# A change to a kernel

A Trainium2 kernel in raw Bass. Each change is traced through the code before it is run; then its result is given, and at the end why.

## The inputs

From the reference program:

~~~python
kernel_name = 'mk_decoder_preln_d1_seqx_r8_9c7a1d'
~~~

The reference program's inputs, by name, type and shape:

~~~text
x: float32 [4, 512, 128]
ctx_768: float32 [4, 32, 96]
L0_attn_W_q: float32 [128, 128]
L0_attn_W_dkv: float32 [128, 32]
L0_attn_W_uk: float32 [32, 128]
L0_attn_W_uv: float32 [32, 128]
L0_attn_W_o: float32 [128, 128]
L0_attn_ln_gamma: float32 [32]
L0_attn_ln_beta: float32 [32]
L0_xattn_Wq: float32 [128, 512]
L0_xattn_Wk: float32 [96, 512]
L0_xattn_Wv: float32 [96, 512]
L0_xattn_Wo: float32 [512, 128]
L0_xattn_bo: float32 [128]
L0_ffn_w_gate: float32 [352, 128]
L0_ffn_w_up: float32 [352, 128]
L0_ffn_w_down: float32 [128, 352]
~~~

## The kernel

This version passes the check below. Parts that the changes do not touch are left out, as marked.

~~~python
import concourse.bass as bass
from concourse import mybir
from contextlib import ExitStack
B, S, DM = 4, 512, 128
P = 128
NT = S // P
H, HD = 16, 8
LAT = 32
NG, GH = 4, 4
XH, XD, XK, CW = 8, 64, 32, 96
XI = XH * XD
FF = 352
BLK = 16
# ... lines 14 to 20 stand in the diff
XSCALE = float(XD) ** -0.5
ROUND = 1.5 * 2.0 ** 22
BIT_DOWN = 1.0 - 2.0 ** -24
NEG = -1.0e30
SPLIT = 6 * HD
Q_PARTS = [(0, 3), (0, 2), (0, 1)]
K_PARTS = [(0, 0, 0), (1, 1), (2,)]
OFF = [0, 512, 1024, 896]
# ... lines 29 to 37 stand in the diff
SCORE_STEPS = [0, 1, 3, 5, 6, 8]
MASK_STEPS = [4, 9]
HALF = 64
TWO_MINUS_ONES = -(1.0 + 0xBF80 * 2.0 ** -23)
MAX_PARTS, MAX_ROWS = 6, 7
WHEN = {"stats": (0, 0), "rstd": (0, 0), "xn": (0, 2), "xnT": (0, 3), "lat": (0, 4), "lat_stats": (0, 8),
# ... lines 44 to 52 left out
def value_work(n, u, steps):
    work = []
# ... lines 55 to 61 left out
def decoder_layer(nc, x, ctx_768, L0_attn_W_q, L0_attn_W_dkv, L0_attn_W_uk, L0_attn_W_uv, L0_attn_W_o,
# ... lines 63 to 65 left out
    ALU, ACT, AX = mybir.AluOpType, mybir.ActivationFunctionType, mybir.AxisListType
    parts_dram = nc.dram_tensor("parts_dram", (2, 6, H * HD, S), bf16).ap()
    ctx = ExitStack()
    with ctx:
        def sb(name, shape, dt=f32):
            return ctx.enter_context(nc.sbuf_tensor(name, shape, dt))
        def pb(name, cols=512, dt=f32):
            return ctx.enter_context(nc.psum_tensor(name, [P, cols], dt))
# ... lines 74 to 90 left out
        def late(shape):
            return carve("late", shape)
        def sem(name):
            return ctx.enter_context(nc.semaphore(name))
# ... lines 95 to 100 left out
        wo = sb("wo", [P, DM])
        gamma = sb("gamma", [LAT, 1])
        beta = sb("beta", [LAT, 1])
        bo = sb("bo", [P, DM])
# ... lines 105 to 118 left out
        wqk = sb("wqk", [P, B, XH, XK])
        vwo = sb("vwo", [P, 2, B, DM])
        wscale = sb("wscale", [P, WALL // BLK])
        wrecip = sb("wrecip", [P, WALL // BLK])
        wguT = sb("wguT", [P, 2, FF])
        wdT = sb("wdT", [P, 3, DM])
        ident = sb("ident", [P, P])
# ... lines 126 to 130 left out
        xin = sb("xin", [P, B, NT, DM])
# ... lines 132 to 154 left out
        oT = sb("oT", [P, G2, S])
        rsum = sb("rsum", [P, G2, NT * GH])
# ... lines 157 to 181 stand in the diff
        normx = late([P, R, DM])
        expx = late([P, R, DM])
        dqx = late([P, R, DM])
        dqxT = late([P, R, P])
        tanh = late([P, R, FF])
        gated = late([P, R, FF])
        hid = late([P, R, FF])
        scaleh = sb("scaleh", [P, R, FFB])
        reciph = sb("reciph", [P, R, FFB])
        dqhT = late([P, R, 3 * P])
# ... lines 192 to 204 stand in the diff
            parts_stored0 parts_stored1 q_half0 q_half1 k_half0 k_half1
            mx_mm rmax_d nhigh_d nlow_d nrows_mm nrows_d nrows_placed st_mm probs_d masked_d pv_mm oT_d
            oTT_mm rsum_d att_d attT_mm attT_d o_mm x1_d stats2_d mv2_d var2_d rstd2_d xn2_d x1b_d xn2T_mm xn2T_d
            sim_mm xmax_d xsh_d xexp_d xden_d xrden_d xprob_d xprobT_mm xprobT_d xo_mm x2_d
            stats3_d mv3_d var3_d rstd3_d xn3_d maxx_d scalex_d recipx_d normx_d clampx_d expx_d sumx_d roundx_d dqx_d
            dqxT_mm dqxT_d gate_mm tanh_d gated_d up_mm hid_d maxh_d scaleh_d reciph_d normh_d clamph_d exph_d
# ... lines 211 to 217 stand in the diff
                eng.nop(nofuse=True)
            elif value > 0:
                eng.wait_ge(s[name], value)
        def blocks(ap):
            return ap.rearrange("p (a c) -> p a c", c=BLK)
        def spread(ap, n):
            return ap.unsqueeze(2).to_broadcast([P, ap.shape[1], n])
# ... lines 225 to 234 left out
        def part_low(eng, ops, b, side):
            n = 2 * b + side
            wait(eng, "mid_d", n + 1)
            ops.tensor_tensor(parts[:, side, 2, :], rest[:, side, :], parts[:, side, 1, :], ALU.subtract)\
                .then_inc(s["low_d"], 1)
        block = ctx.enter_context(nc.Block())
        def in_range(k):
# ... lines 242 to 253 stand in the diff
                sp.dma_start(xin[:, b, :, :], x[b].rearrange("(t p) n -> p t n", p=P)).then_inc(x_loaded[b], 16)
            def store_parts(b, side):
                wait(sp, "low_d", 2 * b + side + 1)
                for half in range(2):
                    wait(sp, ("q_half", "k_half")[side] + str(half), 32 * b)
                at = 0
                for n, lot in enumerate((Q_PARTS, K_PARTS)[side]):
                    width = 3 - n
                    dst = parts_dram[side, at:at + width].rearrange("a p n -> p a n")
                    if side == 0:
                        src = parts[:, side, 0:width, :]
                    else:
                        src = parts[:, side, n:n + 1, :].to_broadcast([P, width, S])
                    sp.dma_start(dst, src).then_inc(s["parts_stored" + str(side)], 16)
                    at += width
            def load_stacks(b, half):
                wait(sp, "st_mm", 6 * (NG * b - 2 + 2 * half))
                if b == 0:
                    wait(sp, "ones_ready", 2)
                for side, stack in ((0, qs), (1, ks)):
                    wait(sp, "parts_stored" + str(side), 48 * (b + 1))
                    src = parts_dram[side].rearrange("a (d h) n -> (a d) h n", h=H)
# ... lines 276 to 279 left out
            def place_max(n):
                wait(sp, "nrows_d", n + 1)
                c = GH // 2 * (n % NG)
                for r in range(2):
                    sp.dma_start(qs[HALF * r + SPLIT:HALF * r + SPLIT + 2, c:c + GH // 2, :],
# ... lines 285 to 292 stand in the diff
            sp.wait_ge(s["zeros_ready"], 1)
            sp.dma_start(wuk_in[0:LAT, :], L0_attn_W_uk).then_inc(s["attn_w_loaded"], 16)
            sp.dma_start(wuv[0:LAT, :], L0_attn_W_uv).then_inc(s["attn_w_loaded"], 16)
            for dst, src in ((context[:, :], ctx_768.rearrange("b k c -> (b k) c")), (xwq[:, :], L0_xattn_Wq),
# ... lines 297 to 299 left out
                sp.dma_start(dst, src).then_inc(s["xattn_w_loaded"], 16)
# ... lines 301 to 304 left out
            for at, src in ((0, L0_ffn_w_gate), (3 * P, L0_ffn_w_up)):
                sp.dma_start(wraw[:, at:at + 2 * P].rearrange("p (c k) -> p c k", c=2),
                             src[0:2 * P].rearrange("(c p) k -> p c k", p=P)).then_inc(s["ffn_w_loaded"], 16)
                sp.dma_start(wraw[0:FF - 2 * P, at + 2 * P:at + 3 * P], src[2 * P:FF]).then_inc(s["ffn_w_loaded"], 16)
            sp.dma_start(wraw[:, 6 * P:WALL], L0_ffn_w_down).then_inc(s["ffn_w_loaded"], 16)
            for b in range(1, B):
# ... lines 311 to 318 stand in the diff
                if in_range(n + 1):
                    place_max(n + 1)
                if g == 1 and 0 <= b < B - 1:
# ... lines 322 to 329 stand in the diff
            g.memset(wuk_in[:, :], 0.0)
            g.memset(wuv[:, :], 0.0)
            g.memset(wraw[:, :], 0.0).then_inc(s["zeros_ready"], 1)
            g.memset(halfneg[:, :], -0.5)
            g.memset(ident[:, :], 0.0)
            g.memset(identb[:, :], 0.0)
            g.memset(causal[:, :], 0.0).then_inc(s["consts_ready"], 1)
            pool.wait_ge(s["consts_ready"], 1)
# ... lines 338 to 342 left out
            g.memset(latT[:, :], 0.0).then_inc(s["consts_ready"], 1)
            def rstd_of(mv, var, rstd, name, sl, n):
                wait(pool, "mv" + name, n + 1)
# ... lines 346 to 351 stand in the diff
                    m = probs[n % 2][:, 2 * pair:2 * pair + 2, OFF[j]:OFF[j] + P]
# ... lines 353 to 397 stand in the diff
                if (g_, u) == WHEN["lat_rstd"]:
                    rstd_of(mvl, varl, rstdl, "l_d", slice(0, NT), b)
# ... lines 400 to 411 left out
            def set_up(n, u):
                if (n, u) == (0, 6):
                    pool.wait_ge(s["w_recip"], 1)
                    g.tensor_tensor(blocks(wnorm[:, :]), blocks(wraw[:, :]), spread(wrecip[:, :], BLK), ALU.mult)\
                        .then_inc(s["w_norm"], 1)
                if (n, u) == (1, 2):
                    finish_fp4(wnorm[:, :], wexp[:, :], wscale[:, :], wraw[:, :], "w_sum", "w_round", "w_dq", 0)
            project(0, *WHEN["rstd"])
            project(0, *WHEN["lat_rstd"])
# ... lines 421 to 433 stand in the diff
                        set_up(n, u)
                    if in_range(n) and u in MASK_STEPS:
                        mask_probs(n, MASK_STEPS.index(u))
        @block.scalar
        def _(act):
            def copy(dst, src, scale=1.0):
                return nc.scalar.activation(dst, src, ACT.Copy, scale=scale)
            for dst, src in ((gamma[:, :], L0_attn_ln_gamma.rearrange("(p a) -> p a", a=1)),
                             (beta[:, :], L0_attn_ln_beta.rearrange("(p a) -> p a", a=1)),
                             (cos[:, :], rope_cos), (sin[:, :], rope_sin), (wo[:, :], L0_attn_W_o)):
                act.dma_start(dst, src).then_inc(s["attn_w_loaded"], 16)
# ... lines 445 to 453 left out
            def project(b, g, u):
# ... lines 455 to 462 left out
                if (g, u) == WHEN["latT"]:
                    act.wait_ge(s["latT_mm"], b + 1)
                    wait(act, "v_mm", b)
                    nc.scalar.activation(latT[0:LAT, :], misc[0][0:LAT, :], ACT.Identity, bias=beta[:, :],
                                         scale=gamma[:, :]).then_inc(s["latT_d"], 1)
# ... lines 468 to 486 left out
            def set_up(step):
# ... lines 488 to 491 left out
                elif step in (1, 2):
                    src = m[:, :].rearrange("p (c k) -> p c k", c=XI // P)
                    dst = (kx, vx)[step - 1]
# ... lines 495 to 507 left out
                else:
                    copy(wdT[:, 0:2, :], m[:, 0:2 * P].rearrange("p (c n) -> p c n", c=2))
                    copy(wdT[0:FF - 2 * P, 2, :], m[0:FF - 2 * P, 2 * P:3 * P]).then_inc(s["set_evac"], 1)
# ... lines 511 to 519 left out
            def max_rows(n):
                act.wait_ge(s["nrows_mm"], n + 1)
                wait(act, "nrows_placed", 32 * n)
                copy(nrows[:, :], banks[MX_BANK + 2][0:2 * GH, 0:S // 2].bitcast(bf16)).then_inc(s["nrows_d"], 1)
            def values_out(n):
# ... lines 525 to 568 stand in the diff
            copy(ks[HALF + 32:P, :, :].rearrange("p c n -> p (c n)"),
                 halfneg[HALF + 32:P, 0:1].to_broadcast([32, H // 2 * S]), 2.0).then_inc(s["ones_ready"], 1)
            act.wait_ge(s["attn_w_loaded"], 16 * 9)
            act.wait_ge(s["consts_ready"], 2)
            for name in ("xnT", "lat", "swap0", "latT", "high0", "swap1", "mid0", "high1", "mid1"):
                project(0, *WHEN[name])
# ... lines 575 to 581 stand in the diff
                    if u == MAX_ROWS and in_range(n + 1):
# ... lines 583 to 590 stand in the diff
                        values_in(b)
                    if (n, u) in SET_UP:
                        if SET_UP.index((n, u)) == 1:
                            act.wait_ge(s["cross_ready"], 1)
                        set_up(SET_UP.index((n, u)))
# ... lines 596 to 598 left out
        def _(dve):
            v = nc.vector
            def row_stats(src, stats, mv, name, tiles, n, places=None):
                for t, at in zip(tiles, places or tiles):
                    last = v.bn_stats(stats[:, t, :], src[:, at, :])
                last.then_inc(s["stats" + name], 1)
                wait(dve, "stats" + name, n + 1)
                for t in tiles:
                    last = v.bn_aggr(mv[:, t, :], stats[:, t, :])
                last.then_inc(s["mv" + name], 1)
            def norm_rows(src, dst, mv, rstd, name, tiles, n, done, places=None):
                wait(dve, "rstd" + name, n + 1)
                for t, at in zip(tiles, places or tiles):
                    last = v.tensor_scalar(dst[:, t, :], src[:, at, :], mv[:, t, 0:1], rstd[:, t:t + 1],
                                           ALU.subtract, ALU.mult)
                last.then_inc(s[done], 1)
            def block_scale(src, scale, recip, max_name, scale_name, recip_name, n):
                v.tensor_reduce(scale, blocks(src), axis=AX.X, op=ALU.max, apply_absolute_value=True)\
                    .then_inc(s[max_name], 1)
                wait(dve, max_name, n + 1)
                v.tensor_scalar(scale, scale, 1.0 / 6.0, 1e-12, ALU.mult, ALU.max).then_inc(s[scale_name], 1)
                wait(dve, scale_name, n + 1)
                v.reciprocal(recip, scale).then_inc(s[recip_name], 1)
            def round_fp4(norm, expo, norm_name, exp_name, clamp_name, sum_name, n):
                wait(dve, norm_name, n + 1)
                v.tensor_scalar(expo.bitcast(i32), norm.bitcast(i32), 0x7F800000, None, ALU.bitwise_and)\
                    .then_inc(s[exp_name], 1)
                wait(dve, exp_name, n + 1)
                v.tensor_scalar(expo, expo, 1.0, ROUND, ALU.max, ALU.mult).then_inc(s[clamp_name], 1)
                wait(dve, clamp_name, n + 1)
                v.scalar_tensor_tensor(norm, norm, BIT_DOWN, expo, ALU.mult, ALU.add).then_inc(s[sum_name], 1)
# ... lines 630 to 669 left out
            def max_unit(n, m):
# ... lines 671 to 676 left out
                for e in range(k):
                    last = v.tensor_tensor_reduce(out=summed[:, m % 2, e * w:(e + 1) * w],
                                                  in0=mxp[m % 3][:, e * w:(e + 1) * w], in1=causal[:, S - w:S],
                                                  scale=1.0, scalar=NEG, op0=ALU.add, op1=ALU.max,
# ... lines 681 to 689 left out
            def normalise(n):
                b, g = n // NG, n % NG
                dve.wait_ge(s["oTT_mm"], n + 1)
                o = pvp[:, :].rearrange("p (t h c) -> p t h c", t=NT, c=32)
# ... lines 694 to 770 stand in the diff
            project(0, *WHEN["xn"])
            v.memset(va[:, :, :, :], 0.0).then_inc(s["va_ready"], 1)
            dve.wait_ge(s["va_ready"], 1)
            v.memset(va[:, :, :, HD:HD + 1], 1.0).then_inc(s["va_ready"], 1)
            dve.wait_ge(s["attn_w_loaded"], 16 * 9)
# ... lines 776 to 787 left out
                max_unit(0, m)
# ... lines 789 to 795 stand in the diff
                    if u == MAX_PARTS and in_range(n + 1):
# ... lines 797 to 804 stand in the diff
                        set_up(n, u)
# ... lines 806 to 809 left out
        def _(pe):
            mm, tr = nc.tensor.matmul, nc.tensor.transpose
            reader = [None, None] + 2 * [("probs_d", 6 * NSLOT)] + 4 * [None]
            def claim(bank, name, count):
                if reader[bank]:
                    wait(pe, *reader[bank])
                reader[bank] = (name, count)
                return banks[bank]
# ... lines 818 to 911 left out
            def score_unit(n, u):
# ... lines 913 to 917 left out
                for j, at in (((0, 0),), ((1, 0), (3, 384)), ((2, 0),))[k]:
                    for r in range(2):
                        rows = slice(HALF * r, HALF * r + SPLIT + 2)
# ... lines 921 to 923 left out
            def values(n, j):
                if j == 0:
                    pe.wait_ge(s["masked_d"], 2 * (n + 1))
                    pe.wait_ge(s["va_d"], n // NG + 1)
# ... lines 928 to 934 left out
            def values_turned(n):
                pe.wait_ge(s["oT_d"], n + 1)
                m = claim(PV_BANK, "att_d", n + 1)
# ... lines 938 to 1006 stand in the diff
            pe.wait_ge(s["attn_w_loaded"], 16 * 9)
# ... lines 1008 to 1013 left out
                max_pair(0, p)
# ... lines 1015 to 1021 stand in the diff
                    if in_range(n) and u in SCORE_STEPS:
# ... lines 1023 to 1030 stand in the diff
                        values_in(b)
                    if (n, u) in SET_UP:
                        set_up(SET_UP.index((n, u)))
# ... lines 1034 to 1044 left out
def rope_tables():
# ... lines 1046 to 1049 left out
    rows = np.arange(H * HD) // H % half
    sign = np.where(np.arange(H * HD) < H * half, -1, 1).astype(np.float32)[:, None]
    return np.cos(angles).astype(np.float32)[rows], sign * np.sin(angles).astype(np.float32)[rows]
def kernel(**inputs):
# ... lines 1054 to 1060 left out
    for name, a in [(n, inputs[n]) for n in _INS] + [("rope_cos", cos), ("rope_sin", sin)]:
        a = _np.ascontiguousarray(a)
        arrays[f"in_{name}"] = a
        args[name] = nc.dram_tensor(f"in_{name}", a.shape, _mybir.dt.from_np(a.dtype), kind="ExternalInput").ap()
    args["out0"] = nc.dram_tensor("out_0", (B, S, DM), _mybir.dt.float32, kind="ExternalOutput").ap()
# ... lines 1066 to 1068 left out
~~~

## The check

Each version is built for the chip and then run in the instruction-level simulator with its race detector on. The run must end, and the outputs must be finite and agree with the reference within bounds. A version can fail by a data race, a semaphore race, a deadlock, NaN or inf, wrong values, a read of memory that it has not written, or a refusal by the build. The simulator fills memory that was never written with NaN and refuses most reads of bytes that still belong to an earlier tile.

## Change 1, to the kernel above

~~~diff
--- before.py
+++ after.py
@@ -14,7 +14,6 @@
 FFB = FF // BLK
 WALL = 3 * P + 3 * P + FF
 R = 4
-RX = R + 1
 G2 = 2
 EPS = 1e-5
 SCALE = float(HD) ** -0.5
@@ -29,9 +28,11 @@
 MX_BANK, PV_BANK = 4, 7
 NSLOT = B * NG
 STAGGER = 2
+ROW_STEPS = 37
 LEAD = 6
-LAST = (B - 1) * NT
-SPACE = 2 * RX * P + R * (9 * P + 4 * XH * XK + 3 * FF + 3 * P)
+NTWO = B * NT // 2
+LAST = NTWO - 2
+SPACE = R * (11 * P + 4 * XH * XK + 3 * FF + 3 * P)
 MAX_STEPS = [((0, 3),), ((0, 4),), ((0, 5), (0, 6)), ((0, 7), (0, 8)), ((0, 9),), ((0, 10), (0, 11)), (), ((1, 0),),
              ((1, 1),), ((1, 2),)]
 PAIR_STEPS = [((0, 2),), (), ((0, 3),), ((0, 4),), ((0, 5),), (), (), ((1, 0),), ((1, 1),), ()]
@@ -157,25 +158,27 @@
         att = sb("att", [P, G2, NT, H, HD])
         attT = late([P, R, P])
         x1 = late([P, R, DM])
-        x1b = late([P, RX, DM])
+        x1b = late([P, R, DM])
         stats2 = sb("stats2", [P, R, 6])
         mv2 = sb("mv2", [P, R, 2])
         var2 = sb("var2", [P, R])
         rstd2 = sb("rstd2", [P, R])
+        shift2 = sb("shift2", [P, R])
         xn2 = late([P, R, DM])
         xn2T = late([P, R, P])
         xmax = sb("xmax", [P, R, XH])
-        xsh = late([P, R, XH, XK])
-        xexp = late([P, R, XH, XK])
+        xsh = late([P, R * XH, XK])
+        xexp = late([P, R * XH, XK])
         xden = sb("xden", [P, R, XH])
         xrden = sb("xrden", [P, R, XH])
         xprob = late([P, R, XH * XK])
         xprobT = late([P, R, 2 * P])
-        x2 = late([P, RX, DM])
+        x2 = late([P, R, DM])
         stats3 = sb("stats3", [P, R, 6])
         mv3 = sb("mv3", [P, R, 2])
         var3 = sb("var3", [P, R])
         rstd3 = sb("rstd3", [P, R])
+        shift3 = sb("shift3", [P, R])
         xn3 = late([P, R, DM])
         scalex = sb("scalex", [P, R, DM // BLK])
         recipx = sb("recipx", [P, R, DM // BLK])
@@ -192,13 +195,23 @@
         outr = sb("outr", [P, NT, DM])
         st2 = pb("st2", 1024)
         stp = [st2[:, 0:512], st2[:, 512:1024]]
-        mxp = [pb(f"mxp{i}") for i in range(3)]
+        mx3 = pb("mx3", 1536)
+        mxp = [mx3[:, 512 * i:512 * i + 512] for i in range(3)]
         pvp = pb("pvp")
-        misc = [pb(f"misc{i}") for i in range(2)]
+        misc2 = pb("misc2", 1024)
+        misc = [misc2[:, 0:512], misc2[:, 512:1024]]
         banks = misc + stp + mxp + [pvp]
         def bank_of(k, side):
-            return side if k < LAST else 2 + k % NT
-        names = """va_ready consts_ready ones_ready cross_ready zeros_ready attn_w_loaded ffn_w_loaded xattn_w_loaded
+            return side + (0 if k < LAST else 2 * (k - LAST + 1))
+        def two_banks(k, cols):
+            wide = misc2 if k < LAST else (st2, mx3)[k - LAST]
+            return wide[:, 0:1024].rearrange("p (i c) -> p i c", i=2)[:, :, 0:cols]
+        def rows_of(k):
+            q = 2 * (k % 2)
+            return k // 2, q, slice(q, q + 2)
+        def flat(ap):
+            return ap.rearrange("p a n -> p (a n)")
+        names = """moved2_d moved3_d shift2_d shift3_d va_ready consts_ready ones_ready cross_ready zeros_ready attn_w_loaded ffn_w_loaded xattn_w_loaded
             w_sorted w_max w_scale w_recip w_norm w_clamp w_exp w_sum w_round w_dq w_tr w_evac
             set_mm set_evac stats1_d mv1_d var1_d rstd1_d xn_d xnT_mm xnT_d lat_mm lat_d statsl_d mvl_d varl_d
             rstdl_d latn_d latT_mm latT_d rope_mm cos_d swapped_d turned_d roped_d high_d rest_d mid_d low_d v_mm va_d
@@ -211,7 +224,7 @@
             sumh_d roundh_d dqh_d dqhT_mm dqhT_d down_mm outr_d""".split()
         s = {n: sem(n) for n in names}
         x_loaded = [sem(f"x_loaded{b}") for b in range(B)]
-        stored = [sem(f"stored{t}") for t in range(NT)]
+        stored = [sem(f"stored{i}") for i in range(2)]
         def wait(eng, name, value):
             if not isinstance(value, int):
                 eng.wait_ge(s[name], value)
@@ -242,12 +255,12 @@
             return 0 <= k < NSLOT
         def row_work(n, u):
             work = []
-            for k in range(B * NT):
-                first = 10 * (k + 5) if k < LAST else 10 * (LAST + 5) - LEAD + STAGGER * (k - LAST)
+            for k in range(NTWO):
+                first = 10 * (NG * (k // 2) + 5) + 20 * (k % 2) if k < LAST else 10 * (NSLOT + 1) - LEAD + STAGGER * (k - LAST)
                 at = 10 * n + u - first
-                if 0 <= at < 40:
-                    work.append(("abcd"[at // 10], k, at % 10))
-            return sorted(work, key=lambda w: ("dcab".index(w[0]), w[1]))
+                if 0 <= at < ROW_STEPS:
+                    work.append((k, at))
+            return work
         @block.sync
         def _(sp):
             def load_x(b):
@@ -285,8 +298,9 @@
                                  nrows[GH * r:GH * r + GH, :]).then_inc(s["nrows_placed"], 16)
             def store(k):
                 wait(sp, "outr_d", k + 1)
-                b, t = k // NT, k % NT
-                sp.dma_start(out0[b, t * P:(t + 1) * P, :], outr[:, t, :]).then_inc(stored[t], 16)
+                b, q, two = rows_of(k)
+                sp.dma_start(out0[b, q * P:(q + 2) * P, :].rearrange("(t p) n -> p t n", p=P), outr[:, two, :])\
+                    .then_inc(stored[k % 2], 16)
             load_x(0)
             sp.dma_start(wdkv[:, :], L0_attn_W_dkv).then_inc(s["attn_w_loaded"], 16)
             sp.dma_start(wq_in[:, :], L0_attn_W_q).then_inc(s["attn_w_loaded"], 16)
@@ -311,8 +325,8 @@
                 load_x(b)
             for n in range(-1, NSLOT + 5):
                 b, g = n // NG, n % NG
-                for k in range(B * NT):
-                    if n == min(k, LAST) + 8:
+                for k in range(NTWO):
+                    if n == (NG * (k // 2) + 2 * (k % 2) + 9 if k < LAST else NSLOT + 4):
                         store(k)
                 if g == 0 and 0 < b < B:
                     load_stacks(b, 1)
@@ -322,8 +336,8 @@
                     store_parts(b + 1, 0)
                     store_parts(b + 1, 1)
                     load_stacks(b + 1, 0)
-            for t in range(NT):
-                sp.wait_ge(stored[t], 16 * B)
+            for i in range(2):
+                sp.wait_ge(stored[i], 16 * B)
         @block.gpsimd
         def _(pool):
             g = nc.gpsimd
@@ -346,6 +360,11 @@
                 g.tensor_scalar(var[:, sl], mv[:, sl, 1], EPS, None, ALU.add).then_inc(s["var" + name], 1)
                 wait(pool, "var" + name, n + 1)
                 g.tensor_tensor(rstd[:, sl], var[:, sl], halfneg[:, sl], ALU.pow).then_inc(s["rstd" + name], 1)
+            def shift_of(mv, var, rstd, shift, name, sl, n):
+                wait(pool, "rstd" + name, n + 1)
+                g.tensor_tensor(var[:, sl], mv[:, sl, 0], rstd[:, sl], ALU.mult).then_inc(s["moved" + name], 1)
+                wait(pool, "moved" + name, n + 1)
+                g.tensor_scalar(shift[:, sl], var[:, sl], -1.0, None, ALU.mult).then_inc(s["shift" + name], 1)
             def mask_probs(n, pair):
                 wait(pool, "probs_d", 6 * n + 3 * pair + 3)
                 for j in range(NT):
@@ -353,45 +372,45 @@
                     last = g.affine_select(out=m, in_=m, compare_op=ALU.is_ge, fill=0.0, base=0,
                                            pattern=[[0, 2], [1, P]], channel_multiplier=-1)
                 last.then_inc(s["masked_d"], 1)
-            def stage_a(k, u):
-                r = k % R
-                if u == 5:
-                    rstd_of(mv2, var2, rstd2, "2_d", slice(r, r + 1), k)
-                    wait(pool, "x1_d", k + 1)
-                    wait(pool, "x2_d", k - RX + 1)
-                    g.tensor_tensor(x1b[:, k % RX, :], x1[:, r, :], bo[:, :], ALU.add).then_inc(s["x1b_d"], 1)
-            def stage_b(k, u):
-                r = k % R
-                if u == 4:
-                    wait(pool, "xrden_d", k + 1)
-                    wait(pool, "xprobT_mm", k - R + 1)
-                    g.tensor_tensor(xprob[:, r, :].rearrange("p (h k) -> p h k", k=XK), xexp[:, r, :, :],
-                                    spread(xrden[:, r, :], XK), ALU.mult).then_inc(s["xprob_d"], 1)
-                if u == 7:
-                    rstd_of(mv3, var3, rstd3, "3_d", slice(r, r + 1), k)
-                if u == 9:
-                    wait(pool, "recipx_d", k + 1)
-                    wait(pool, "dqx_d", k - R + 1)
-                    g.tensor_tensor(blocks(normx[:, r, :]), blocks(xn3[:, r, :]), spread(recipx[:, r, :], BLK),
-                                    ALU.mult).then_inc(s["normx_d"], 1)
             def finish_fp4(norm, expo, scale, dst, sum_name, round_name, dq_name, n):
                 wait(pool, sum_name, n + 1)
                 g.tensor_tensor(norm, norm, expo, ALU.subtract).then_inc(s[round_name], 1)
                 wait(pool, round_name, n + 1)
                 g.tensor_tensor(blocks(dst), blocks(norm), spread(scale, BLK), ALU.mult).then_inc(s[dq_name], 1)
-            def stage_c(k, u):
-                r = k % R
-                if u == 0:
-                    wait(pool, "dqxT_mm", k - R + 1)
-                    finish_fp4(normx[:, r, :], expx[:, r, :], scalex[:, r, :], dqx[:, r, :], "sumx_d", "roundx_d",
-                               "dqx_d", k)
-                if u == 7:
+            def rows(k, at):
+                b, q, two = rows_of(k)
+                if at == 5:
+                    rstd_of(mv2, var2, rstd2, "2_d", two, k)
+                    shift_of(mv2, var2, rstd2, shift2, "2_d", two, k)
+                    wait(pool, "x1_d", k + 1)
+                    wait(pool, "x2_d", k - 1)
+                    g.tensor_tensor(x1b[:, two, :], x1[:, two, :], bo[:, :].unsqueeze(1).to_broadcast([P, 2, DM]),
+                                    ALU.add).then_inc(s["x1b_d"], 1)
+                if at == 15:
+                    wait(pool, "xrden_d", k + 1)
+                    wait(pool, "xprobT_mm", k - 1)
+                    heads = slice(XH * q, XH * q + 2 * XH)
+                    g.tensor_tensor(flat(xprob[:, two, :]).rearrange("p (h k) -> p h k", k=XK), xexp[:, heads, :],
+                                    spread(flat(xrden[:, two, :]), XK), ALU.mult).then_inc(s["xprob_d"], 1)
+                if at == 18:
+                    rstd_of(mv3, var3, rstd3, "3_d", two, k)
+                    shift_of(mv3, var3, rstd3, shift3, "3_d", two, k)
+                if at == 21:
+                    wait(pool, "recipx_d", k + 1)
+                    wait(pool, "dqx_d", k - 1)
+                    g.tensor_tensor(blocks(flat(normx[:, two, :])), blocks(flat(xn3[:, two, :])),
+                                    spread(flat(recipx[:, two, :]), BLK), ALU.mult).then_inc(s["normx_d"], 1)
+                if at == 23:
+                    wait(pool, "dqxT_mm", k - 1)
+                    finish_fp4(flat(normx[:, two, :]), flat(expx[:, two, :]), flat(scalex[:, two, :]),
+                               flat(dqx[:, two, :]), "sumx_d", "roundx_d", "dqx_d", k)
+                if at == 29:
                     wait(pool, "reciph_d", k + 1)
-                    g.tensor_tensor(blocks(tanh[:, r, :]), blocks(hid[:, r, :]), spread(reciph[:, r, :], BLK),
-                                    ALU.mult).then_inc(s["normh_d"], 1)
-                if u == 9:
-                    finish_fp4(tanh[:, r, :], gated[:, r, :], scaleh[:, r, :], hid[:, r, :], "sumh_d", "roundh_d",
-                               "dqh_d", k)
+                    g.tensor_tensor(blocks(flat(tanh[:, two, :])), blocks(flat(hid[:, two, :])),
+                                    spread(flat(reciph[:, two, :]), BLK), ALU.mult).then_inc(s["normh_d"], 1)
+                if at == 32:
+                    finish_fp4(flat(tanh[:, two, :]), flat(gated[:, two, :]), flat(scaleh[:, two, :]),
+                               flat(hid[:, two, :]), "sumh_d", "roundh_d", "dqh_d", k)
             def project(b, g_, u):
                 if (g_, u) == WHEN["rstd"]:
                     rstd_of(mv1, var1, rstd1, "1_d", slice(0, NT), b)
@@ -421,13 +440,11 @@
             pool.wait_ge(s["latn_d"], 1)
             g.memset(kx[:, :, :, :], 0.0)
             g.memset(vx[:, :, :, :], 0.0).then_inc(s["cross_ready"], 1)
-            stages = {"a": stage_a, "b": stage_b, "c": stage_c}
             for n in range(NSLOT + 5):
                 b, g_ = n // NG, n % NG
                 for u in range(10):
-                    for stage, k, step in row_work(n, u):
-                        if stage in stages:
-                            stages[stage](k, step)
+                    for k, at in row_work(n, u):
+                        rows(k, at)
                     if b < B - 1:
                         project(b + 1, g_, u)
                     if b == 0:
@@ -525,44 +542,53 @@
                 act.wait_ge(s["pv_mm"], n + 1)
                 wait(act, "oTT_mm", n - 1)
                 copy(oT[:, n % G2, :], pvp[:, :]).then_inc(s["oT_d"], 1)
-            def stage_a(k, u):
-                r = k % R
-                if u == 2:
+            def norm_rows(src, dst, shift, rstd, name, k, done):
+                b, q, two = rows_of(k)
+                wait(act, "shift" + name, k + 1)
+                for i in (q, q + 1):
+                    last = nc.scalar.activation(dst[:, i, :], src[:, i, :], ACT.Identity, bias=shift[:, i:i + 1],
+                                                scale=rstd[:, i:i + 1])
+                last.then_inc(s[done], 1)
+            def rows(k, at):
+                b, q, two = rows_of(k)
+                m = banks[bank_of(k, at >= 20)]
+                if at == 2:
                     act.wait_ge(s["attT_mm"], k + 1)
-                    wait(act, "o_mm", k - R + 1)
-                    copy(attT[:, r, :], banks[bank_of(k, 0)][:, 0:P]).then_inc(s["attT_d"], 1)
-                if u == 9:
+                    wait(act, "o_mm", k - 1)
+                    copy(flat(attT[:, two, :]), m[:, 0:2 * P]).then_inc(s["attT_d"], 1)
+                if at == 7:
+                    wait(act, "xn2T_mm", k - 1)
+                    norm_rows(x1, xn2, shift2, rstd2, "2_d", k, "xn2_d")
+                if at == 9:
                     act.wait_ge(s["xn2T_mm"], k + 1)
-                    wait(act, "sim_mm", k - R + 1)
-                    copy(xn2T[:, r, :], banks[bank_of(k, 0)][:, 0:P]).then_inc(s["xn2T_d"], 1)
-            def stage_b(k, u):
-                r = k % R
-                if u == 2:
+                    wait(act, "sim_mm", k - 1)
+                    copy(flat(xn2T[:, two, :]), m[:, 0:2 * P]).then_inc(s["xn2T_d"], 1)
+                if at == 13:
                     act.wait_ge(s["xsh_d"], k + 1)
-                    wait(act, "xprob_d", k - R + 1)
-                    nc.scalar.activation(xexp[:, r, :, :], xsh[:, r, :, :], ACT.Exp).then_inc(s["xexp_d"], 1)
-                if u == 5:
+                    wait(act, "xprob_d", k - 1)
+                    heads = slice(XH * q, XH * q + 2 * XH)
+                    nc.scalar.activation(xexp[:, heads, :], xsh[:, heads, :], ACT.Exp).then_inc(s["xexp_d"], 1)
+                if at == 16:
                     act.wait_ge(s["xprobT_mm"], k + 1)
-                    wait(act, "xo_mm", k - R + 1)
-                    copy(xprobT[:, r, :], banks[bank_of(k, 0)][:, 0:2 * P]).then_inc(s["xprobT_d"], 1)
-            def stage_c(k, u):
-                r = k % R
-                if u == 3:
+                    wait(act, "xo_mm", k - 1)
+                    copy(flat(xprobT[:, two, :]), m[:, 0:4 * P]).then_inc(s["xprobT_d"], 1)
+                if at == 20:
+                    wait(act, "normx_d", k - 1)
+                    norm_rows(x2, xn3, shift3, rstd3, "3_d", k, "xn3_d")
+                if at == 25:
                     act.wait_ge(s["dqxT_mm"], k + 1)
-                    wait(act, "up_mm", k - R + 1)
-                    copy(dqxT[:, r, :], banks[bank_of(k, 1)][:, 0:P]).then_inc(s["dqxT_d"], 1)
-                if u == 4:
+                    wait(act, "up_mm", k - 1)
+                    copy(flat(dqxT[:, two, :]), m[:, 0:2 * P]).then_inc(s["dqxT_d"], 1)
+                if at == 26:
                     act.wait_ge(s["gate_mm"], k + 1)
-                    wait(act, "dqh_d", k - R + 1)
-                    nc.scalar.activation(tanh[:, r, :], banks[bank_of(k, 1)][:, 0:FF], ACT.Tanh, scale=0.5)\
+                    wait(act, "dqh_d", k - 1)
+                    nc.scalar.activation(tanh[:, two, :], two_banks(k, FF), ACT.Tanh, scale=0.5)\
                         .then_inc(s["tanh_d"], 1)
-            def stage_d(k, u):
-                r = k % R
-                if u == 1:
+                if at == 34:
                     act.wait_ge(s["dqhT_mm"], k + 1)
-                    wait(act, "down_mm", k - R + 1)
-                    copy(dqhT[:, r, 0:2 * P], banks[bank_of(k, 1)][:, 0:2 * P])
-                    copy(dqhT[0:FF - 2 * P, r, 2 * P:3 * P], banks[bank_of(k, 1)][0:FF - 2 * P, 2 * P:3 * P])\
+                    wait(act, "down_mm", k - 1)
+                    copy(dqhT[:, two, 0:2 * P], two_banks(k, 2 * P))
+                    copy(dqhT[0:FF - 2 * P, two, 2 * P:3 * P], two_banks(k, 3 * P)[0:FF - 2 * P, :, 2 * P:3 * P])\
                         .then_inc(s["dqhT_d"], 1)
             act.wait_ge(s["consts_ready"], 1)
             nc.scalar.activation(warm[:, :], halfneg[:, :], ACT.Exp)
@@ -575,7 +601,6 @@
             act.wait_ge(s["va_ready"], 2)
             values_in(0)
             max_rows(0)
-            stages = {"a": stage_a, "b": stage_b, "c": stage_c, "d": stage_d}
             for n in range(NSLOT + 5):
                 b, g = n // NG, n % NG
                 for u in range(10):
@@ -583,8 +608,8 @@
                         max_rows(n + 1)
                     if in_range(n) and u in SCORE_STEPS:
                         exp_unit(n, SCORE_STEPS.index(u))
-                    for stage, k, step in row_work(n, u):
-                        stages[stage](k, step)
+                    for k, at in row_work(n, u):
+                        rows(k, at)
                     if b < B - 1:
                         project(b + 1, g, u)
                     if 0 < b < B and (g, u) == VALUES_IN:
@@ -694,77 +719,75 @@
                 v.reciprocal(rsum[:, n % G2, :].rearrange("p (t h) -> p t h", t=NT), o[:, :, :, HD])\
                     .then_inc(s["rsum_d"], 1)
                 dve.wait_ge(s["rsum_d"], n + 1)
-                wait(dve, "attT_mm", NT * (b - 1))
+                wait(dve, "attT_mm", 2 * (b - 1))
                 total = rsum[:, n % G2, :].rearrange("p (t h) -> p t h", t=NT).unsqueeze(3)
                 v.tensor_tensor(att[:, b % G2, :, GH * g:GH * g + GH, :], o[:, :, :, 0:HD],
                                 total.to_broadcast([P, NT, GH, HD]), ALU.mult).then_inc(s["att_d"], 1)
-            def stage_a(k, u):
-                r = k % R
-                if u == 4:
+            def rows(k, at):
+                b, q, two = rows_of(k)
+                m = banks[bank_of(k, at >= 20)]
+                heads = slice(XH * q, XH * q + 2 * XH)
+                if at == 4:
                     dve.wait_ge(s["o_mm"], k + 1)
-                    wait(dve, "x1b_d", k - R + 1)
-                    v.tensor_tensor(x1[:, r, :], banks[bank_of(k, 0)][:, 0:DM], xin[:, k // NT, k % NT, :], ALU.add)\
-                        .then_inc(s["x1_d"], 1)
+                    wait(dve, "x1b_d", k - 1)
+                    wait(dve, "xn2_d", k - 1)
+                    v.tensor_tensor(x1[:, two, :], m[:, 0:2 * DM].rearrange("p (t n) -> p t n", t=2), xin[:, b, two, :],
+                                    ALU.add).then_inc(s["x1_d"], 1)
                     dve.wait_ge(s["x1_d"], k + 1)
-                    row_stats(x1, stats2, mv2, "2_d", [r], k)
-                if u == 7:
-                    wait(dve, "xn2T_mm", k - R + 1)
-                    norm_rows(x1, xn2, mv2, rstd2, "2_d", [r], k, "xn2_d")
-            def stage_b(k, u):
-                r = k % R
-                if u == 1:
+                    row_stats(x1, stats2, mv2, "2_d", [q, q + 1], k)
+                if at == 12:
                     dve.wait_ge(s["sim_mm"], k + 1)
-                    sim = banks[bank_of(k, 0)][:, 0:XH * XK].rearrange("p (h k) -> p h k", k=XK)
-                    v.tensor_reduce(xmax[:, r, :], sim, axis=AX.X, op=ALU.max).then_inc(s["xmax_d"], 1)
+                    sim = m[:, 0:2 * XH * XK].rearrange("p (h k) -> p h k", k=XK)
+                    top = flat(xmax[:, two, :])
+                    v.tensor_reduce(top, sim, axis=AX.X, op=ALU.max).then_inc(s["xmax_d"], 1)
                     dve.wait_ge(s["xmax_d"], k + 1)
-                    wait(dve, "xexp_d", k - R + 1)
-                    v.tensor_tensor(xsh[:, r, :, :], sim, spread(xmax[:, r, :], XK), ALU.subtract)\
-                        .then_inc(s["xsh_d"], 1)
-                if u == 3:
+                    wait(dve, "xexp_d", k - 1)
+                    v.tensor_tensor(xsh[:, heads, :], sim, spread(top, XK), ALU.subtract).then_inc(s["xsh_d"], 1)
+                if at == 14:
+                    den = flat(xden[:, two, :])
                     dve.wait_ge(s["xexp_d"], k + 1)
-                    v.tensor_reduce(xden[:, r, :], xexp[:, r, :, :], axis=AX.X, op=ALU.add).then_inc(s["xden_d"], 1)
+                    v.tensor_reduce(den, xexp[:, heads, :], axis=AX.X, op=ALU.add).then_inc(s["xden_d"], 1)
                     dve.wait_ge(s["xden_d"], k + 1)
-                    wait(dve, "xprob_d", k - R + 1)
-                    v.reciprocal(xrden[:, r, :], xden[:, r, :]).then_inc(s["xrden_d"], 1)
-                if u == 7:
+                    wait(dve, "xprob_d", k - 1)
+                    v.reciprocal(flat(xrden[:, two, :]), den).then_inc(s["xrden_d"], 1)
+                if at == 18:
                     dve.wait_ge(s["xo_mm"], k + 1)
                     dve.wait_ge(s["x1b_d"], k + 1)
-                    wait(dve, "outr_d", k - RX + 1)
-                    v.tensor_tensor(x2[:, k % RX, :], banks[bank_of(k, 0)][:, 0:DM], x1b[:, k % RX, :], ALU.add).then_inc(s["x2_d"], 1)
+                    wait(dve, "outr_d", k - 1)
+                    v.tensor_tensor(flat(x2[:, two, :]), m[:, 0:2 * DM], flat(x1b[:, two, :]), ALU.add)\
+                        .then_inc(s["x2_d"], 1)
                     dve.wait_ge(s["x2_d"], k + 1)
-                    row_stats(x2, stats3, mv3, "3_d", [r], k, [k % RX])
-                if u == 9:
-                    wait(dve, "normx_d", k - R + 1)
-                    norm_rows(x2, xn3, mv3, rstd3, "3_d", [r], k, "xn3_d", [k % RX])
-                    wait(dve, "xn3_d", k + 1)
-                    wait(dve, "dqx_d", k - R + 1)
-                    block_scale(xn3[:, r, :], scalex[:, r, :], recipx[:, r, :], "maxx_d", "scalex_d", "recipx_d", k)
-            def stage_c(k, u):
-                r = k % R
-                if u == 0:
-                    wait(dve, "roundx_d", k - R + 1)
-                    round_fp4(normx[:, r, :], expx[:, r, :], "normx_d", "expx_d", "clampx_d", "sumx_d", k)
-                if u == 5:
+                    row_stats(x2, stats3, mv3, "3_d", [q, q + 1], k)
+                if at == 21:
+                    dve.wait_ge(s["xn3_d"], k + 1)
+                    wait(dve, "dqx_d", k - 1)
+                    block_scale(flat(xn3[:, two, :]), flat(scalex[:, two, :]), flat(recipx[:, two, :]), "maxx_d",
+                                "scalex_d", "recipx_d", k)
+                if at == 23:
+                    wait(dve, "roundx_d", k - 1)
+                    round_fp4(flat(normx[:, two, :]), flat(expx[:, two, :]), "normx_d", "expx_d", "clampx_d", "sumx_d", k)
+                if at == 27:
                     dve.wait_ge(s["tanh_d"], k + 1)
-                    wait(dve, "roundh_d", k - R + 1)
-                    v.scalar_tensor_tensor(gated[:, r, :], tanh[:, r, :], 1.0, banks[bank_of(k, 1)][:, 0:FF], ALU.add, ALU.mult)\
+                    wait(dve, "roundh_d", k - 1)
+                    v.scalar_tensor_tensor(gated[:, two, :], tanh[:, two, :], 1.0, two_banks(k, FF), ALU.add, ALU.mult)\
                         .then_inc(s["gated_d"], 1)
-                if u == 6:
+                if at == 28:
                     dve.wait_ge(s["up_mm"], k + 1)
-                    wait(dve, "dqhT_mm", k - R + 1)
-                    v.scalar_tensor_tensor(hid[:, r, :], gated[:, r, :], 0.5, banks[bank_of(k, 1)][:, 0:FF], ALU.mult, ALU.mult)\
+                    wait(dve, "dqhT_mm", k - 1)
+                    v.scalar_tensor_tensor(hid[:, two, :], gated[:, two, :], 0.5, two_banks(k, FF), ALU.mult, ALU.mult)\
                         .then_inc(s["hid_d"], 1)
+                if at == 29:
                     dve.wait_ge(s["hid_d"], k + 1)
-                    wait(dve, "dqh_d", k - R + 1)
-                    block_scale(hid[:, r, :], scaleh[:, r, :], reciph[:, r, :], "maxh_d", "scaleh_d", "reciph_d", k)
-                if u == 8:
-                    round_fp4(tanh[:, r, :], gated[:, r, :], "normh_d", "exph_d", "clamph_d", "sumh_d", k)
-            def stage_d(k, u):
-                if u == 2:
+                    wait(dve, "dqh_d", k - 1)
+                    block_scale(flat(hid[:, two, :]), flat(scaleh[:, two, :]), flat(reciph[:, two, :]), "maxh_d",
+                                "scaleh_d", "reciph_d", k)
+                if at == 31:
+                    round_fp4(flat(tanh[:, two, :]), flat(gated[:, two, :]), "normh_d", "exph_d", "clamph_d", "sumh_d", k)
+                if at == 36:
                     dve.wait_ge(s["down_mm"], k + 1)
-                    if k >= NT:
-                        dve.wait_ge(stored[k % NT], 16 * (k // NT))
-                    v.tensor_tensor(outr[:, k % NT, :], banks[bank_of(k, 1)][:, 0:DM], x2[:, k % RX, :], ALU.add)\
+                    if k >= 2:
+                        dve.wait_ge(stored[k % 2], 16 * (k // 2))
+                    v.tensor_tensor(flat(outr[:, two, :]), m[:, 0:2 * DM], flat(x2[:, two, :]), ALU.add)\
                         .then_inc(s["outr_d"], 1)
             v.memset(ks[32:HALF, :, :].rearrange("p c n -> p (c n)").bitcast(f32), TWO_MINUS_ONES)                .then_inc(s["ones_ready"], 1)
             project(0, *WHEN["stats"])
@@ -789,7 +812,6 @@
             max_parts(0)
             for m in range(3):
                 max_unit(1, m)
-            stages = {"a": stage_a, "b": stage_b, "c": stage_c, "d": stage_d}
             for n in range(NSLOT + 5):
                 b, g = n // NG, n % NG
                 for u in range(10):
@@ -797,8 +819,8 @@
                         max_parts(n + 1)
                     for m, _ in value_work(n, u, (6,)):
                         normalise(m)
-                    for stage, k, step in row_work(n, u):
-                        stages[stage](k, step)
+                    for k, at in row_work(n, u):
+                        rows(k, at)
                     if b < B - 1:
                         project(b + 1, g, u)
                     if b == 0:
@@ -938,69 +960,80 @@
                 for t in range(NT):
                     last = tr(m[:, t * P:(t + 1) * P], oT[:, n % G2, t * P:(t + 1) * P], ident[:, :])
                 last.then_inc(s["oTT_mm"], 1)
-            def stage_a(k, u):
-                r, b, t = k % R, k // NT, k % NT
-                if u == 2:
+            def rows(k, at):
+                b, q, two = rows_of(k)
+                if at == 2:
                     pe.wait_ge(s["att_d"], NG * (b + 1))
                     m = claim(bank_of(k, 0), "attT_d", k + 1)
-                    tr(m[:, 0:P], att[:, b % G2, t, :, :].rearrange("p h d -> p (h d)"), ident[:, :])\
-                        .then_inc(s["attT_mm"], 1)
-                if u == 4:
+                    for i in range(2):
+                        last = tr(m[:, i * P:(i + 1) * P], att[:, b % G2, q + i, :, :].rearrange("p h d -> p (h d)"),
+                                  ident[:, :])
+                    last.then_inc(s["attT_mm"], 1)
+                if at == 4:
                     pe.wait_ge(s["attT_d"], k + 1)
                     m = claim(bank_of(k, 0), "x1_d", k + 1)
-                    mm(m[:, 0:DM], attT[:, r, :], wo[:, :], start=True, stop=True).then_inc(s["o_mm"], 1)
-                if u == 9:
+                    for i in range(2):
+                        last = mm(m[:, i * DM:(i + 1) * DM], attT[:, q + i, :], wo[:, :], start=True, stop=True)
+                    last.then_inc(s["o_mm"], 1)
+                if at == 9:
                     pe.wait_ge(s["xn2_d"], k + 1)
                     m = claim(bank_of(k, 0), "xn2T_d", k + 1)
-                    tr(m[:, 0:P], xn2[:, r, :], ident[:, :]).then_inc(s["xn2T_mm"], 1)
-            def stage_b(k, u):
-                r, b = k % R, k // NT
-                if u == 1:
+                    for i in range(2):
+                        last = tr(m[:, i * P:(i + 1) * P], xn2[:, q + i, :], ident[:, :])
+                    last.then_inc(s["xn2T_mm"], 1)
+                if at == 11:
                     pe.wait_ge(s["xn2T_d"], k + 1)
                     m = claim(bank_of(k, 0), "xsh_d", k + 1)
-                    mm(m[:, 0:XH * XK], xn2T[:, r, :], wqk[:, b, :, :].rearrange("p h k -> p (h k)"),
-                       start=True, stop=True).then_inc(s["sim_mm"], 1)
-                if u == 5:
+                    w = XH * XK
+                    for i in range(2):
+                        last = mm(m[:, i * w:(i + 1) * w], xn2T[:, q + i, :], wqk[:, b, :, :].rearrange("p h k -> p (h k)"),
+                                  start=True, stop=True)
+                    last.then_inc(s["sim_mm"], 1)
+                if at == 16:
                     pe.wait_ge(s["xprob_d"], k + 1)
                     m = claim(bank_of(k, 0), "xprobT_d", k + 1)
-                    for c in range(2):
-                        last = tr(m[:, c * P:(c + 1) * P], xprob[:, r, c * P:(c + 1) * P], ident[:, :])
+                    for i in range(2):
+                        for c in range(2):
+                            last = tr(m[:, (2 * i + c) * P:(2 * i + c + 1) * P], xprob[:, q + i, c * P:(c + 1) * P],
+                                      ident[:, :])
                     last.then_inc(s["xprobT_mm"], 1)
-                if u == 7:
+                if at == 18:
                     pe.wait_ge(s["xprobT_d"], k + 1)
                     m = claim(bank_of(k, 0), "x2_d", k + 1)
-                    for c in range(2):
-                        last = mm(m[:, 0:DM], xprobT[:, r, c * P:(c + 1) * P], vwo[:, c, b, :],
-                                  start=(c == 0), stop=(c == 1))
+                    for i in range(2):
+                        for c in range(2):
+                            last = mm(m[:, i * DM:(i + 1) * DM], xprobT[:, q + i, c * P:(c + 1) * P], vwo[:, c, b, :],
+                                      start=(c == 0), stop=(c == 1))
                     last.then_inc(s["xo_mm"], 1)
-            def stage_c(k, u):
-                r = k % R
-                if u == 3:
+                if at == 25:
                     pe.wait_ge(s["dqx_d"], k + 1)
                     m = claim(bank_of(k, 1), "dqxT_d", k + 1)
-                    tr(m[:, 0:P], dqx[:, r, :], ident[:, :]).then_inc(s["dqxT_mm"], 1)
-                if u == 4:
-                    pe.wait_ge(s["dqxT_d"], k + 1)
-                    m = claim(bank_of(k, 1), "gated_d", k + 1)
-                    mm(m[:, 0:FF], dqxT[:, r, :], wguT[:, 0, :], start=True, stop=True).then_inc(s["gate_mm"], 1)
-                if u == 6:
-                    m = claim(bank_of(k, 1), "hid_d", k + 1)
-                    mm(m[:, 0:FF], dqxT[:, r, :], wguT[:, 1, :], start=True, stop=True).then_inc(s["up_mm"], 1)
-            def stage_d(k, u):
-                if u == 1:
+                    for i in range(2):
+                        last = tr(m[:, i * P:(i + 1) * P], dqx[:, q + i, :], ident[:, :])
+                    last.then_inc(s["dqxT_mm"], 1)
+                for name, step, which, reader_name in (("gate_mm", 26, 0, "gated_d"), ("up_mm", 28, 1, "hid_d")):
+                    if at == step:
+                        pe.wait_ge(s["dqxT_d"], k + 1)
+                        for i in range(2):
+                            m = claim(bank_of(k, i), reader_name, k + 1)
+                            last = mm(m[:, 0:FF], dqxT[:, q + i, :], wguT[:, which, :], start=True, stop=True)
+                        last.then_inc(s[name], 1)
+                if at == 34:
                     pe.wait_ge(s["dqh_d"], k + 1)
-                    m = claim(bank_of(k, 1), "dqhT_d", k + 1)
-                    for c in range(3):
-                        w = min(P, FF - c * P)
-                        last = tr(m[0:w, c * P:(c + 1) * P], hid[:, k % R, c * P:c * P + w], ident[:, :])
+                    for i in range(2):
+                        m = claim(bank_of(k, i), "dqhT_d", k + 1)
+                        for c in range(3):
+                            w = min(P, FF - c * P)
+                            last = tr(m[0:w, c * P:(c + 1) * P], hid[:, q + i, c * P:c * P + w], ident[:, :])
                     last.then_inc(s["dqhT_mm"], 1)
-                if u == 2:
+                if at == 35:
                     pe.wait_ge(s["dqhT_d"], k + 1)
                     m = claim(bank_of(k, 1), "outr_d", k + 1)
-                    for c in range(3):
-                        w = min(P, FF - c * P)
-                        last = mm(m[:, 0:DM], dqhT[0:w, k % R, c * P:(c + 1) * P], wdT[0:w, c, :],
-                                  start=(c == 0), stop=(c == 2))
+                    for i in range(2):
+                        for c in range(3):
+                            w = min(P, FF - c * P)
+                            last = mm(m[:, i * DM:(i + 1) * DM], dqhT[0:w, q + i, c * P:(c + 1) * P], wdT[0:w, c, :],
+                                      start=(c == 0), stop=(c == 2))
                     last.then_inc(s["down_mm"], 1)
             pe.wait_ge(s["consts_ready"], 2)
             project(0, *WHEN["xnT"])
@@ -1015,7 +1048,6 @@
             max_rows(0)
             for p in range(2):
                 max_pair(1, p)
-            stages = {"a": stage_a, "b": stage_b, "c": stage_c, "d": stage_d}
             for n in range(NSLOT + 5):
                 b, g = n // NG, n % NG
                 for u in range(10):
@@ -1023,8 +1055,8 @@
                         score_unit(n, SCORE_STEPS.index(u))
                     if u == MAX_ROWS and in_range(n + 1):
                         max_rows(n + 1)
-                    for stage, k, step in row_work(n, u):
-                        stages[stage](k, step)
+                    for k, at in row_work(n, u):
+                        rows(k, at)
                     if b < B - 1:
                         project(b + 1, g, u)
                     if 0 < b < B and (g, u) == VALUES_IN:
~~~

### Trace

1. Hunks in order.
 - Constants: `RX` goes; `ROW_STEPS = 37`, `NTWO = 8`, `LAST = 6`; `SPACE` is re-summed.
 - Tiles: `x1b` and `x2` shrink to R = 4 slots; `xsh`/`xexp` become `[P, R*XH, XK]`; `shift2`, `shift3` are new.
 - PSUM: `mx3` (1536 columns) and `misc2` (1024) replace five one-bank tensors; `bank_of` is changed, and `two_banks`, `rows_of`, `flat` are added.
 - Semaphores: `moved2_d`, `moved3_d`, `shift2_d`, `shift3_d` are new; `stored` drops from 4 to 2.
 - `row_work`: k counts pairs of row tiles, at runs 0..36.
 - Sync: `store` moves two tiles; its slot formula changes.
 - Pool, ACT, DVE, PE: stages a to d become `rows(k, at)`; the two normalisations move from DVE to ACT as scale and bias.

2. Space. Late tiles, per R: attT 128, x1 128, x1b 128, xn2 128, xn2T 128, x2 128, xn3 128, normx, expx, dqx, dqxT 4×128. That is 11P. xsh, xexp, xprob give 3×256, and xprobT 2P = 256, so 4·XH·XK. tanh, gated, hid give 3FF; dqhT 3P. The sum equals `SPACE`. Old: 2·5·128 + 4·9·128 = 5888 in the P terms; new 4·11·128 = 5632. Late space shrinks by 1 KiB; the shifts add small tiles. Semaphores: four added, two removed. PSUM: misc 2, st 2, mx 3, pv 1 = 8 banks, unchanged. Order is now st2, mx3, pvp, misc2, each a multiple of 2 KiB, so each slice of 512 fp32 is one bank.

3. Schedule. k=0: first = 50; k=1: 70; k=2: 90; k=3: 110; k=4: 130; k=5: 150; k=6: 10·17−6 = 164; k=7: 166. k=0 spans 50..86 and k=1 70..106. k=7 ends at 202; the loop runs n to 20, u to 9, so 209. Pairs overlap: k at steps 20..36 against k+1 at 0..16. `att_d` for b=0 needs 4 normalises; k=0 step 2 is at 52, inside slot 5. For b=3, NSLOT=16: att_d needs normalise(15); k=6 step 2 is at 166 (n=16,u=6). `value_work` is left out; the old first tile had the same base, 10·(12+5)−6 = 164, so step 2 also fell at 166, and normalise precedes rows in the DVE loop.

4. Banks. For k<6, at<20 uses bank 0, at≥20 bank 1, but gate, up and dqhT write both banks 0 and 1 through `claim(bank_of(k, i), ...)`. Question: does k+1's chain in bank 0 collide with gate of k? Claims serialise: each claim waits for the previous claimant's reader. k=0 gate at 26 is trip 76, k=1 at trip 76 is step 6. k=1's bank-0 claims: 2 (trip 72), 4 (74), 9 (79). At trip 76 gate claims bank 0, waiting for `x1_d` ≥ 2, signalled on DVE at trip 74. up at 78 claims waiting `gated_d` ≥ 1 (DVE 77). k=1 step 9 at 79 waits `hid_d` ≥ 1 (DVE 78). k=0 step 34 at 84 claims both; k=1 step 14 there; sim claimed at 81 (step 11), reader `xsh_d` at 82. k=1 step 16 at trip 86 follows `dqhT_d` ≥ 1 (ACT 84). k=0 down at 85 is bank 1 alone. All reader waits are on earlier trips.

5. Is `claim`'s single reader enough? attT is read by ACT (`attT_d`), o by DVE (`x1_d`), xn2T by ACT, sim by DVE twice with the last signalling `xsh_d`; the xmax reduce precedes it and is waited by `xmax_d`. dqhT is copied by ACT twice; the second carries `dqhT_d`. ACT is FIFO, and its first copy precedes that completion.

6. Projection also uses `misc` banks: `act.wait_ge(s["latT_mm"], b + 1)` and `misc[0][0:LAT, :]`. Its claims are left out, and whether direct readers elsewhere bypass claim is not printed; the banks list keeps `misc` entries under the same indices. For k=6, bank_of is side+2 (st2), k=7 side+4 (mx3 banks 4 and 5). `two_banks(6)` = st2, `two_banks(7)` = mx3[0:1024], matching. Bank 4 is MX_BANK; its max work ends with slot 15 before trip 160. Bank 2 and 3 readers are preset to `("probs_d", 96)`, which holds score exps; score_unit apparently bypasses claim, ending at trip 158, before 166.

7. Issue-order cycles. k=6 and k=7 offset by 2 trips use separate banks. Within one trip `row_work` lists lower k first on every engine. Take one trip of k: step 18: PE xo_mm; DVE x2, stats; Pool rstd, shift; PE waits only xprobT_d (16). Step 16: Pool xprob at 15, PE tr, ACT copy. Step 9: ACT xn2 at 7 after Pool at 5 after DVE stats at 4. Step 21: DVE waits xn3_d (ACT 20); block_scale; Pool at 21 waits recipx_d; step 23 DVE round_fp4 waits normx_d; Pool finishes; PE 25 waits dqx_d. Step 29: DVE block_scale, Pool normh; 31 DVE; 32 Pool; 34 PE; 35 PE; 36 DVE. Forward everywhere.

8. Reuse waits carry k−1 with slots of k % 2, so pair k reuses pair k−2: k−2 is done when the count is k−1. Correct. Check each overwritten tile:
 - x1[two]: DVE waits x1b_d and xn2_d ≥ k−1. Readers are Pool, ACT, and DVE stats (`stats2_d` waited).
 - x1b: waits x2_d. x2: read by ACT norm, DVE stats and outr; waits outr_d, which follows xn3 transitively; DVE itself waited xn3_d at 21.
 - var2: Pool writes var by add, pow reads it, then `shift_of` overwrites var after `rstd2_d`, then waits moved. Next pair uses another column pair.
 - rstd2 and shift2: read by ACT norm for k−2; pool writes at step 5 after mv2 ≥ k+1, which follows DVE's xn2_d ≥ k−1 wait. Closed.
 - rstd3/shift3: mv3 follows x2 write, after outr_d k−1, after xn3. Closed.
 - mv2: now read by Pool only; rewritten after x1_d whose wait on xn2_d ≥ k−1 follows shift_d. Closed.
 - xn3: ACT waits normx_d ≥ k−1; DVE's reduce of xn3 precedes recipx, hence normx. Closed.
 - tanh: ACT waits dqh_d ≥ k−1; norm uses tanh, finishing before dqh.

9. gated, hid. gated waits roundh_d ≥ k−1; hid waits dqhT_mm ≥ k−1. But normh waits? Pool writes `tanh` from hid after reciph; DVE read tanh in gated, earlier. `hid` at 28 reads gated with no printed wait on `gated_d` by DVE: PE's `up` claims with `gated_d` before `up_mm`, and DVE waits up_mm. up's claim of each bank: both previously gate's reader `gated_d` k+1, provided no intervening claim. Between trips 76 and 78, other row claims at 77 and 78: k+1 steps 7, 8, none; a project claim on bank 0 may intervene, yet bank 1 or that claim itself would wait gated_d first. Closed.

10. The same ordering for two-bank PSUM reads: up in bank 0 after project's possible claim in between gate and its reader waits too. `gate_mm` fires on the last matmul; PE matmuls complete in program order, as the Trainium skill says of TensorE.

11. Accumulation groups: xo for i=0 finishes (start, stop) before i=1 starts in the same bank. The skill's PSUM page says a start clears bits, not data, so the first result stays. Down likewise. Sim: 2×256 = 512 columns, one bank. xprobT 4×128 = 512.

12. Operands. ACT `dqhT[0:96, two, 256:384]` from `two_banks(k, 384)[0:96,:,256:384]`: shapes [96,2,128] agree. tanh [P,2,352] from strided PSUM spanning two banks: legal, the advanced-details page allows multi-bank reads. The scalar_tensor_tensor calls take one PSUM input. `flat` of `two` slices is contiguous. `rsum`-style `spread(flat(xrden), XK)` gives [P,16,32], matching xexp heads 16. `spread` reads ap.shape[1]=16. `flat(xn3)` 256 → blocks 16; recipx flat 2·8 = 16. hid 704/16 = 44 = 2·22. `mv2[:, sl, 1]` is [P,2], matching halfneg if wide enough; it served slice(0, NT).

13. Arithmetic: out = rstd·x − mean·rstd equals the old form. ACT Identity with pointer scale and bias is already used for latT.

14. DVE attT wait in normalise: `2*(b−1)` pairs, all of batch b−2: correct. Stores: k=0 at n=9, outr at trip 86; k=5 n=4·2+2+9 = 19, k=6,7 n=20. `place_max`, `store_parts` order on SP: store(k) at n=9 waits for trip 86, forward enough. k=4 n=17. outr wait `stored[k%2] ≥ 16·(k//2)`: k=2 needs store(0), issued at n=9; DVE at 126. k=6 step 36 at trip 200 needs store(4), n=17. Final waits 16·4 = 64 per semaphore. Each semaphore has one DMA in flight because outr k waits. DMA shapes: [P,2,128] both sides.

15. x1 uses `xin[:, b, two, :]`, loaded; its x_loaded wait is elsewhere on DVE (stats). Tail tiles dependent on set-up: wguT and wdT for k=0 now are needed at trips 76 and 85, against earlier tile steps at 74 and 82 before; not earlier. wqk need was at 61, now 61; vwo at 67, now 68.

16. Late carving may alias early tiles; the `carve` lines are left out. New layout shifts addresses within the late arena but the first late write moves no earlier (attT at 52). The riskiest new access is PE's use of bank 0 for k's gate beside k+1's chain; `claim` with `x1_d`, `hid_d` and `dqhT_d` orders it. No fault stands; forecast is a pass, with residual doubt on hidden bank users and the arena.

Verdict before the run: it passes the check (chance of passing: 79 in 100).

### Result

The version deadlocked.

~~~text
DeadlockException: Deadlock detected!
simulate(): machine quiescent with 16 timeline(s) still parked — deadlock:
  Core 0: DVE waits for an instruction of its own.
  Core 0: DVE is stuck at I-2875 (TensorTensor, kernel.py:757): outr_d (Sem230) is 5 and must be >= 6. DV
~~~

## Trying a fix

DVE is parked on a count that its own queue raises later: `outr_d` is 5 and must be 6. Among the printed waits this is step 18's `wait(dve, "outr_d", k - 1)` with k=7, which guards the `x2` slots of pair 5. Trace step 8 took such waits as correct by count, but did not compare the trips. Pair 5 starts at 150, so its step 36 is on trip 186. Pair 7 starts at 166, so its step 18 is on trip 184, ahead of that write. The change shrank `x2` from `RX` slots to two pairs, yet kept `STAGGER` at 2 per k when k became two tiles. With `x2` kept at two pairs and this wait as it is, the start of pair 7 must be at least 168. Doubling the stagger restores the old two trips per tile and needs no space. The other printed `k - 1` waits span at most three steps against a distance of 16, so none needs mending.

~~~diff
--- before.py
+++ after.py
@@ -257,5 +257,5 @@
             work = []
             for k in range(NTWO):
-                first = 10 * (NG * (k // 2) + 5) + 20 * (k % 2) if k < LAST else 10 * (NSLOT + 1) - LEAD + STAGGER * (k - LAST)
+                first = 10 * (NG * (k // 2) + 5) + 20 * (k % 2) if k < LAST else 10 * (NSLOT + 1) - LEAD + 2 * STAGGER * (k - LAST)
                 at = 10 * n + u - first
                 if 0 <= at < ROW_STEPS:
~~~

Pair 7 now starts at 168. Its step 18 shares trip 186 with pair 5's step 36, and `row_work` lists the lower k first, so DVE issues the awaited write first. Pair 7 ends on trip 204, within 209, and its store at n=20 still follows store 5 at n=19. Pair 6 keeps its start, and banks 4 and 5 stay with pair 7. The remaining risk is a race or wrong value that the deadlock hid in the tail. Chance of passing: 86 in 100.

The patched version passed the check.

The run confirms that starting pair 7 two trips later removes the deadlock, and no hidden fault showed; the patched version was not run on a chip. This cures the fault, since the awaited write is now issued first. It gives up two trips of overlap between pairs 6 and 7; `STAGGER = 4` would give the same starts. "span at most three steps" is false: Pool's step 5 waits for `x2_d` of step 18, thirteen steps on, still under 16.

## Why change 1 failed

The rule comes from the code and the message: an engine's in-order program cannot pass a wait whose increment it issues later itself.

Before the change `x2` had five one-tile slots. The last tile, k=15, started at 170 and wrote `x2` at trip 187, after tile 10, started at 150, had given its last read at 182. Earlier pairs escape in the failing version: k−2 starts 40 trips before, or 34 for k=6 after k=4.

A chip would hang too (not run): the Trainium skill calls the VectorE queue strict FIFO, and no other printed line raises `outr_d`.

The trace in hindsight. Step 8 failed. It listed "x2: read by ACT norm, DVE stats and outr; waits outr_d" and called the reuse counts right, which they are as data protection. It never asked whether the awaited count exists when DVE reaches the wait.

Step 7 ended "Forward everywhere" after following steps within one pair, plus the two-trip offset of pairs 6 and 7. The wait that crosses from pair 7 to pair 5 was not timed. Step 3's "k at steps 20..36 against k+1 at 0..16" holds only for a spacing of 20.

Step 3 had already printed both starts, so adding the two step numbers to them shows the deadlock before any run.

To carry over. When a pipeline's buffers are cut to fewer slots and its last items start closer together, compute for each reuse wait the trip of the wait and the trip of the awaited increment, for the tightest pair of items, and above all where one engine issues both.
